# Node passes d and c: result stores moved from the GpSimd queue to the Sync queue; load/store order on Sync in the edge passes

A Trainium2 kernel in raw Bass, reviewed for correctness before it was run.

## The reference

~~~python
import numpy as np
import jax
import jax.numpy as jnp
def _softmax(x, axis=-1):
    return jax.nn.softmax(x, axis=axis)
def _gelu(x):
    return jax.nn.gelu(x, approximate=True)
def _silu(x):
    return jax.nn.silu(x)
def _sigmoid(x):
    return jax.nn.sigmoid(x)
def _layernorm(x, axis=-1, eps=1e-05):
    m = jnp.mean(x, axis=axis, keepdims=True)
    v = jnp.var(x, axis=axis, keepdims=True)
    return (x - m) / jnp.sqrt(v + eps)
def _scatter_add(tgt, idx, src, axis=0):
    return tgt.at[idx].add(src)
def _segment_sum(src, seg, n):
    return jax.ops.segment_sum(src, seg, n)
kernel_name = 'mk_gnn_preln_d2_gnn_r64_2a3422'
def setup_inputs(seed: int=0):
    np.random.seed(seed)
    _w = jnp.asarray
    def _rec_inputs():
        import jax
        import jax.numpy as jnp
        _gk = jax.random.key(seed)
        x = -0.0003713 + 1 * jax.random.normal(jax.random.fold_in(_gk, 1), (100000, 128), jnp.float32)
        src = jax.random.randint(jax.random.fold_in(_gk, 2), (50000,), 0, 100000, jnp.int32)
        dst = jax.random.randint(jax.random.fold_in(_gk, 3), (50000,), 0, 100000, jnp.int32)
        _o = jnp.argsort(dst, stable=True)
        src = src[_o]
        dst = dst[_o]
        edge_weight = jax.random.uniform(jax.random.fold_in(_gk, 12), (50000,), jnp.float32, 0.0, 0.999998)
        return (x, src, dst, edge_weight)
    x, src, dst, edge_weight = _rec_inputs()
    def _L0_gnn_setup():
        import jax, jax.numpy as jnp
        import numpy as np
        NEG_SLOPE = 0.2
        EPS = 1e-16
        N_NODES = 100000
        N_EDGES = 25000
        CHANNELS = 128
        M_LAYERS = 3
        def _gat_conv(x, src, dst, W, a_src, a_dst, b, n_nodes):
            h = x @ W
            s = h @ a_src
            d = h @ a_dst
            e = s[src] + d[dst]
            e = jnp.where(e > 0, e, NEG_SLOPE * e)
            e_max = jax.ops.segment_max(e, dst, num_segments=n_nodes)
            e_max = jnp.where(jnp.isfinite(e_max), e_max, 0.0)
            w = jnp.exp(e - e_max[dst])
            denom = jax.ops.segment_sum(w, dst, num_segments=n_nodes)
            alpha = w / (denom[dst] + EPS)
            out = jax.ops.segment_sum(alpha[:, None] * h[src], dst, num_segments=n_nodes)
            return out + b
        key = jax.random.key(seed)
        k1, k2, k3, k4, k5 = jax.random.split(key, 5)
        x = jax.random.normal(k1, (N_NODES, CHANNELS), dtype=jnp.float32)
        edge_index = jax.random.randint(k2, (2, N_EDGES), 0, N_NODES, dtype=jnp.int64)
        Ws = jax.random.normal(k3, (M_LAYERS, CHANNELS, CHANNELS), dtype=jnp.float32) / np.sqrt(CHANNELS)
        att_src = jax.random.normal(k4, (M_LAYERS, CHANNELS), dtype=jnp.float32) / np.sqrt(CHANNELS)
        att_dst = jax.random.normal(k5, (M_LAYERS, CHANNELS), dtype=jnp.float32) / np.sqrt(CHANNELS)
        bias = jnp.zeros((M_LAYERS, CHANNELS), dtype=jnp.float32)
        return {'x': x, 'edge_index': edge_index, 'Ws': Ws, 'att_src': att_src, 'att_dst': att_dst, 'bias': bias}
    _L0_gnn_all = _L0_gnn_setup()
    _L0_gnn_in = {k: v for k, v in _L0_gnn_all.items() if k in ('Ws', 'att_src', 'att_dst', 'bias')}
    del _L0_gnn_all
    def _L1_gnn_setup():
        import jax, jax.numpy as jnp
        import numpy as np
        N = 50000
        E = 12500
        D = 128
        def _glorot(key, shape):
            fan_in = shape[0]
            return jax.random.normal(key, shape, dtype=jnp.float32) * (1.0 / np.sqrt(fan_in))
        def _gnn_layer(edge_index, x, edge_attr, norm, We, be, Wn, bn):
            src, dst = (edge_index[0], edge_index[1])
            parts = [x[src], x[dst]]
            if edge_attr is not None:
                parts.append(edge_attr)
            e = jax.nn.relu(jnp.concatenate(parts, axis=-1) @ We + be)
            msg = e * norm[:, None] if norm is not None else e
            agg = jax.ops.segment_sum(msg, dst, num_segments=x.shape[0])
            x_new = jax.nn.relu(jnp.concatenate([x, agg], axis=-1) @ Wn + bn)
            return (x_new, e)
        key = jax.random.key(seed)
        ks = jax.random.split(key, 16)
        inp = {'edge_index': jax.random.randint(ks[0], (2, E), 0, N, dtype=jnp.int64), 'z': jax.random.normal(ks[1], (N, D), dtype=jnp.float32), 'norm': jax.random.uniform(ks[2], (E,), dtype=jnp.float32), 'We0': _glorot(ks[3], (2 * D, D)), 'be0': jnp.zeros((D,), jnp.float32), 'Wn0': _glorot(ks[4], (2 * D, D)), 'bn0': jnp.zeros((D,), jnp.float32), 'We1': _glorot(ks[5], (3 * D, D)), 'be1': jnp.zeros((D,), jnp.float32), 'Wn1': _glorot(ks[6], (2 * D, D)), 'bn1': jnp.zeros((D,), jnp.float32), 'We2': _glorot(ks[7], (3 * D, D)), 'be2': jnp.zeros((D,), jnp.float32), 'Wn2': _glorot(ks[8], (2 * D, D)), 'bn2': jnp.zeros((D,), jnp.float32)}
        return inp
    _L1_gnn_all = _L1_gnn_setup()
    _L1_gnn_in = {k: v for k, v in _L1_gnn_all.items() if k in ('We0', 'be0', 'Wn0', 'bn0', 'We1', 'be1', 'Wn1', 'bn1', 'We2', 'be2', 'Wn2', 'bn2')}
    del _L1_gnn_all
    return {'x': x, 'src': src, 'dst': dst, 'edge_weight': edge_weight, 'L0_gnn_Ws': _L0_gnn_in['Ws'], 'L0_gnn_att_src': _L0_gnn_in['att_src'], 'L0_gnn_att_dst': _L0_gnn_in['att_dst'], 'L0_gnn_bias': _L0_gnn_in['bias'], 'L1_gnn_We0': _L1_gnn_in['We0'], 'L1_gnn_be0': _L1_gnn_in['be0'], 'L1_gnn_Wn0': _L1_gnn_in['Wn0'], 'L1_gnn_bn0': _L1_gnn_in['bn0'], 'L1_gnn_We1': _L1_gnn_in['We1'], 'L1_gnn_be1': _L1_gnn_in['be1'], 'L1_gnn_Wn1': _L1_gnn_in['Wn1'], 'L1_gnn_bn1': _L1_gnn_in['bn1'], 'L1_gnn_We2': _L1_gnn_in['We2'], 'L1_gnn_be2': _L1_gnn_in['be2'], 'L1_gnn_Wn2': _L1_gnn_in['Wn2'], 'L1_gnn_bn2': _L1_gnn_in['bn2']}
def reference(x, src, dst, edge_weight, L0_gnn_Ws, L0_gnn_att_src, L0_gnn_att_dst, L0_gnn_bias, L1_gnn_We0, L1_gnn_be0, L1_gnn_Wn0, L1_gnn_bn0, L1_gnn_We1, L1_gnn_be1, L1_gnn_Wn1, L1_gnn_bn1, L1_gnn_We2, L1_gnn_be2, L1_gnn_Wn2, L1_gnn_bn2):
    import jax
    import jax.numpy as jnp
    def _L0_gnn_ref(x, edge_index, Ws, att_src, att_dst, bias):
        import jax, jax.numpy as jnp
        import numpy as np
        NEG_SLOPE = 0.2
        EPS = 1e-16
        N_NODES = 100000
        N_EDGES = 25000
        CHANNELS = 128
        M_LAYERS = 3
        def _gat_conv(x, src, dst, W, a_src, a_dst, b, n_nodes):
            h = x @ W
            s = h @ a_src
            d = h @ a_dst
            e = s[src] + d[dst]
            e = jnp.where(e > 0, e, NEG_SLOPE * e)
            e_max = jax.ops.segment_max(e, dst, num_segments=n_nodes)
            e_max = jnp.where(jnp.isfinite(e_max), e_max, 0.0)
            w = jnp.exp(e - e_max[dst])
            denom = jax.ops.segment_sum(w, dst, num_segments=n_nodes)
            alpha = w / (denom[dst] + EPS)
            out = jax.ops.segment_sum(alpha[:, None] * h[src], dst, num_segments=n_nodes)
            return out + b
        n = x.shape[0]
        loop = jnp.arange(n, dtype=edge_index.dtype)
        src = jnp.concatenate([edge_index[0], loop])
        dst = jnp.concatenate([edge_index[1], loop])
        for m in range(Ws.shape[0]):
            x = x + jax.nn.sigmoid(_gat_conv(x, src, dst, Ws[m], att_src[m], att_dst[m], bias[m], n))
        return x
    def _L1_gnn_ref(edge_index, z, norm, We0, be0, Wn0, bn0, We1, be1, Wn1, bn1, We2, be2, Wn2, bn2):
        import jax, jax.numpy as jnp
        import numpy as np
        N = 50000
        E = 12500
        D = 128
        def _glorot(key, shape):
            fan_in = shape[0]
            return jax.random.normal(key, shape, dtype=jnp.float32) * (1.0 / np.sqrt(fan_in))
        def _gnn_layer(edge_index, x, edge_attr, norm, We, be, Wn, bn):
            src, dst = (edge_index[0], edge_index[1])
            parts = [x[src], x[dst]]
            if edge_attr is not None:
                parts.append(edge_attr)
            e = jax.nn.relu(jnp.concatenate(parts, axis=-1) @ We + be)
            msg = e * norm[:, None] if norm is not None else e
            agg = jax.ops.segment_sum(msg, dst, num_segments=x.shape[0])
            x_new = jax.nn.relu(jnp.concatenate([x, agg], axis=-1) @ Wn + bn)
            return (x_new, e)
        x, edge_attr = _gnn_layer(edge_index, z, None, norm, We0, be0, Wn0, bn0)
        x, edge_attr = _gnn_layer(edge_index, x, edge_attr, norm, We1, be1, Wn1, bn1)
        x, edge_attr = _gnn_layer(edge_index, x, edge_attr, norm, We2, be2, Wn2, bn2)
        return x
    edge_index = jnp.stack([src, dst])
    h = jnp.maximum(_layernorm(x, axis=-1), 0.0)
    x = x + _L0_gnn_ref(h, edge_index, L0_gnn_Ws, L0_gnn_att_src, L0_gnn_att_dst, L0_gnn_bias)
    h = jnp.maximum(_layernorm(x, axis=-1), 0.0)
    x = x + _L1_gnn_ref(edge_index, h, edge_weight, L1_gnn_We0, L1_gnn_be0, L1_gnn_Wn0, L1_gnn_bn0, L1_gnn_We1, L1_gnn_be1, L1_gnn_Wn1, L1_gnn_bn1, L1_gnn_We2, L1_gnn_be2, L1_gnn_Wn2, L1_gnn_bn2)
    return x
_drawn_inputs = setup_inputs
def setup_inputs(seed=0):
    import zlib
    import numpy as np
    out = dict(_drawn_inputs(seed))
    spreads = {'L0_gnn_bias': (0.0, 0.549),
     'L1_gnn_be0': (0.0, 0.8),
     'L1_gnn_bn0': (0.0, 0.8),
     'L1_gnn_be1': (0.0, 0.8),
     'L1_gnn_bn1': (0.0, 2.0),
     'L1_gnn_be2': (0.0, 2.0),
     'L1_gnn_bn2': (0.0, 2.0)}
    factors = {'edge_weight': 4.354,
     'L0_gnn_att_src': 6.411,
     'L0_gnn_att_dst': 55.159,
     'L1_gnn_We0': 3.938,
     'L1_gnn_We1': 3.498,
     'L1_gnn_We2': 3.83}
    for name, (base, spread) in spreads.items():
        noise = np.random.default_rng([zlib.crc32(name.encode()), seed]).standard_normal(out[name].shape)
        drawn = base * np.exp(spread * noise) if base else spread * noise
        out[name] = jnp.asarray(drawn.astype(out[name].dtype))
    for name, factor in factors.items():
        out[name] = (out[name] * factor).astype(out[name].dtype)
    return out
~~~

## The kernel before

This version passed the check below.

Parts that the change does not touch are left out, as marked.

~~~python
import numpy as np
import concourse.bass as bass
from concourse import mybir
from contextlib import ExitStack
N = 100000
E = 50000
C = 128
P = 128
U = 4
GE = -(-E // (P * U))
EP = GE * P * U
EF = E // (P * U)
ER = E - EF * P * U
NB = GE * U * 2
BJ = 7
BP = NB // BJ
ROWS = EP + NB + N
NODE0 = EP + NB
W0 = 132
GN = N // (P * U)
TAIL = N - GN * P * U
TP, TU = 80, 2
assert BP * BJ == NB and TP * TU == TAIL and BP <= P
LAYERS = 3
SKIP = 1 << 18
FAR = 1.0e30
EPS = 1e-5
SLOPE = 0.2
NF = 12
(DST, NORM, KEEP, CARRIED, SRCI, DSTI, OUTI, MAPI, MAPV) = range(9)
UE = 4
UD = 2
# ... lines 33 to 47 left out
def uses_before(since, slot):
    return len([g for g in range(since, since + GE) if g % UE == slot])
def pipeline(eng, groups, work, un, base=0, last_peeled=0):
    low = min(lag for lag, _ in work)
    work = [(lag - low, fn) for lag, fn in work]
# ... lines 53 to 76 left out
def build(nc, x, edges, edge_w, dst_rows, src_lookups, bnd_rows, bnd_cols, bnd_numbers, slot_numbers, node_numbers,
# ... lines 78 to 80 left out
    ALU, ACT = mybir.AluOpType, mybir.ActivationFunctionType
    V, S, T, Q = nc.vector, nc.scalar, nc.tensor, nc.gpsimd
    ds = bass.ds
    NT = GE * U
    def dram(name, shape, dt=f32):
        return nc.dram_tensor(name, shape, dt, kind="Internal").ap()
# ... lines 87 to 96 left out
    with ExitStack() as ctx:
        def sb(name, shape, dt=f32, c=None):
            return (c or ctx).enter_context(nc.sbuf_tensor(name, shape, dt))
        settled = {}
        in_phase = []
        def sem(name):
            in_phase.append(nc.alloc_semaphore(name=name))
# ... lines 104 to 108 left out
        def settle(eng):
            if eng.engine not in settled:
                settled[eng.engine] = nc.alloc_semaphore(name=f"settled_{len(settled)}")
# ... lines 112 to 114 left out
        banks = [ctx.enter_context(nc.psum_tensor(f"bank{k}", [P, U, P], f32)) for k in range(8)]
# ... lines 116 to 141 left out
        with ExitStack() as c1:
# ... lines 143 to 173 left out
            with nc.Block() as block:
# ... lines 175 to 283 left out
                def _(sp):
                    sp.wait_ge(s_dv, mark["cleared"])
                    with nc.allow_non_contiguous_dma("boundary numbers among padding"):
                        for to, of in edge_loads:
                            sp.dma_start(to, of).then_inc(s_el, 16)
                    for to, of in consts:
                        sp.dma_start(to, of).then_inc(s_cl, 16)
                    sp.wait_ge(s_dv, mark["masks"])
                    sp.dma_start(bmasks.rearrange("g r e -> g (r e)"),
# ... lines 293 to 317 left out
        def norm_vector_b(v, z, t, n, p, u):
# ... lines 319 to 321 left out
            V.scalar_tensor_tensor(out=t["sc"][0:p, 3, 0:u], in0=t["mv"][0:p, 0:u, 0], scalar=-1.0,
                                   in1=t["sc"][0:p, 2, 0:u], op0=ALU.mult, op1=ALU.mult).then_inc(z["shift"], 1)
        def norm_scalar_b(a, z, t, rows, to, n, p, u):
            a.wait_ge(z["shift"], n)
            for k in range(u):
                last = S.activation(to[0:p, k, 0:C], rows[0:p, k, :], ACT.Relu,
                                    bias=t["sc"][0:p, 3, k:k + 1], scale=t["sc"][0:p, 2, k:k + 1])
            last.then_inc(z["done"], 1)
        def shape_of(g):
            return (TP, TU) if g.i is None and g.c - g.base == GN else (P, U)
        def node_rows(t, g, first=0):
            p, u = shape_of(g)
            return t[ds(g.at(P * U) + first, p * u), :].rearrange("(p u) c -> p u c", p=p)
        def slot_rows(t, g):
            return t[ds(g.at(P * U), P * U), :].rearrange("(p u) c -> p u c", p=P)
        def norm_pass(name, groups, load_from, store_to, width, un, peeled, numbers=None):
# ... lines 338 to 340 left out
            with ExitStack() as c2:
# ... lines 342 to 346 left out
                with nc.Block() as block:
                    @block.sync
                    def _(sp):
                        if numbers:
                            sp.dma_start(num[:, :], node_numbers).then_inc(z_nc, 16)
                            sp.dma_start(tnum[0:TP, :], tail_numbers).then_inc(z_nc, 16)
                        def load(g):
                            p, u = shape_of(g) if numbers else (P, U)
                            sp.wait_ge(z["done"], g.count())
                            settle(sp)
                            sp.dma_start(rows[g.slot][0:p, 0:u, :], load_from(g)).then_inc(z_ld[g.slot], 16)
                        pipeline(sp, groups, [(0, load)], un, last_peeled=peeled)
                    @block.gpsimd
                    def _(q):
                        q.sem_inc(z["done"], un)
                        def store(g):
                            p, u = shape_of(g) if numbers else (P, U)
                            q.wait_ge(z["done"], g.count(1 + un))
                            if numbers:
                                q.wait_ge(z_nx, g.count(2))
# ... lines 367 to 410 left out
        with ExitStack() as c2:
# ... lines 412 to 416 left out
            with nc.Block() as block:
                @block.sync
                def _(sp):
                    def load(g):
                        after_dma(sp, x_mp[g.slot], g, 16 * U)
                        settle(sp)
                        sp.dma_start(es[g.slot][:, :, :], records[ds(g.at(1), 1), :, :].rearrange(
                            "a p w -> (a p) w")).then_inc(x_es[g.slot], 16)
                    def store(g):
                        sp.wait_ge(x_gx[g.slot], g.uses(1, 16 * U))
                        settle(sp)
                        sp.dma_start(slot_rows(raw_rows, g), rows[g.slot][:, :, :]).then_inc(x_st[g.slot], 16)
                        sp.wait_ge(z["done"], g.count())
                        settle(sp)
                        sp.dma_start(slot_rows(own0, g), h[g.slot][:, :, :]).then_inc(x_st[g.slot], 16)
# ... lines 432 to 435 left out
                def _(q):
                    def first(g):
# ... lines 438 to 447 left out
                        for u in range(U):
                            q.indirect_dma_start(
# ... lines 450 to 452 left out
                                bounds_check=N * (W0 // 4) - 1, oob_is_err=False).then_inc(x_mp[b], 16)
                    pipeline(q, GE, [(0, first)], UE)
                    for k in range(UE):
                        q.wait_ge(x_mp[k], 16 * U * ((GE - k + UE - 1) // UE))
                @block.vector
                def _(v):
# ... lines 459 to 461 left out
                    def second(g):
                        norm_vector_b(v, z, t[g.slot], g.count(), P, U)
                    pipeline(v, GE, [(1, second), (0, first)], UE)
                @block.scalar
                def _(a):
                    def first(g):
                        norm_scalar_a(a, z, t[g.slot], g.count(), P, U)
                    def second(g):
                        after_dma(a, x_st[g.slot], g, 32)
                        norm_scalar_b(a, z, t[g.slot], rows[g.slot], h[g.slot], g.count(), P, U)
                    pipeline(a, GE, [(1, second), (0, first)], UE)
        end_phase()
        zb = norm_sems("boundary_norm")
        b_gx, b_st = sem("boundary_gathered"), sem("boundary_stored")
        with ExitStack() as c2:
# ... lines 477 to 480 left out
            with nc.Block() as block:
                @block.gpsimd
                def _(q):
                    for j in range(BJ):
# ... lines 485 to 488 left out
                    for j in range(BJ):
                        q.indirect_dma_start(
                            out=map_view, out_offset=bass.IndirectOffsetOnAxis(ap=bmapi[:, j:j + 1], axis=0),
                            in_=bmapv[:, j, :], in_offset=None,
                            bounds_check=N * (W0 // 4) - 1, oob_is_err=False).then_inc(b_st, 16)
                    q.wait_ge(zb["done"], 1)
                    settle(q)
                    q.dma_start(boundary_rows(own0, EP), hb[:, :, :]).then_inc(b_st, 16)
                    q.wait_ge(b_st, 16 * (BJ + 1))
# ... lines 498 to 505 left out
                    norm_scalar_b(a, zb, tbn, braw, hb, 1, BP, BJ)
        end_phase()
        d_ld, d_xl, d_st = sems("d_loaded", 4), sems("d_x_loaded", 4), [sems(f"d_stored{m}_", 2) for m in range(3)]
        d_t0, d_c0 = sem("d_transposed"), sem("d_copied")
        d_mm, d_sg, d_ad, d_tr, d_rw = (sems(f"d_{k}", 3) for k in ("product", "gate", "added", "back", "rows"))
        with ExitStack() as c2:
            rows = [sb(f"d_rows{k}", [P, U, C], f32, c2) for k in range(4)]
            xr = [sb(f"d_xr{k}", [P, U, C], f32, c2) for k in range(4)]
            xT = [[sb(f"d_xT{m}_{k}", [C, U, P], f32, c2) for k in range(2)] for m in range(4)]
            sg = [[sb(f"d_sg{m}_{k}", [C, U, P], f32, c2) for k in range(2)] for m in range(3)]
            ro = [[sb(f"d_ro{m}_{k}", [P, U, C], f32, c2) for k in range(2)] for m in range(3)]
            def node_out(m, g):
                return node_rows(mid_nodes, g) if m == 2 else node_rows(tables[m + 1], g, NODE0)
            with nc.Block() as block:
                @block.sync
                def _(sp):
                    def load(g):
                        p, u = shape_of(g)
                        sp.wait_ge(d_t0, g.count())
                        settle(sp)
                        sp.dma_start(rows[g.slot][0:p, 0:u, :], node_rows(tables[0], g)[:, :, 0:C])\
                          .then_inc(d_ld[g.slot], 16)
                        sp.wait_ge(d_rw[2], g.count())
                        settle(sp)
                        sp.dma_start(xr[g.slot][0:p, 0:u, :], node_rows(x, g)).then_inc(d_xl[g.slot], 16)
                    sp.sem_inc(d_t0, 4)
                    sp.sem_inc(d_rw[2], 4)
                    pipeline(sp, GN + 1, [(0, load)], 4, last_peeled=1)
                @block.gpsimd
                def _(q):
                    def store(m):
                        def fn(g):
                            p, u = shape_of(g)
                            k = g.slot % 2
                            q.wait_ge(d_rw[m], g.count(5 if m == 2 else 2))
                            settle(q)
                            q.dma_start(node_out(m, g), ro[m][k][0:p, 0:u, :]).then_inc(d_st[m][k], 16)
                        return fn
                    pipeline(q, GN + 1, [(m + 1, store(m)) for m in (2, 1, 0)], 4, last_peeled=1)
                    for m in range(3):
                        for k in range(2):
                            q.wait_ge(d_st[m][k], 16 * ((GN + 2 - k) // 2))
                @block.tensor
                def _(pe):
                    def enter(g):
                        p, u = shape_of(g)
                        pe.wait_ge(d_ld[g.slot], g.uses())
                        pe.wait_ge(d_c0, g.count())
                        for k in range(u):
                            last = T.transpose(banks[0][:, k, 0:p], rows[g.slot][0:p, k, :], ident[0:p, 0:p])
                        last.then_inc(d_t0, 1)
                    def product(m):
                        def fn(g):
                            p, u = shape_of(g)
                            pe.wait_ge(d_c0 if m == 0 else d_ad[m - 1], g.count(2 if m == 0 else 1))
                            pe.wait_ge(d_sg[m], g.count())
                            T.matmul(banks[1 + m][:, 0:u, 0:p], lhsT=gat_w[:, m, :],
                                     rhs=xT[m][g.slot % 2][:, 0:u, 0:p], start=True, stop=True)\
                             .then_inc(d_mm[m], 1)
                        return fn
                    def back(m):
                        def fn(g):
                            p, u = shape_of(g)
                            pe.wait_ge(d_ad[m], g.count())
                            pe.wait_ge(d_rw[m], g.count(1 if m < 2 else 4))
                            for k in range(u):
                                last = T.transpose(banks[4 + m][0:p, k, :], xT[m + 1][g.slot % 2][:, k, 0:p],
                                                   ident[:, :])
                            last.then_inc(d_tr[m], 1)
                        return fn
                    pipeline(pe, GN + 1, [(4, back(2)), (3, product(2)), (3, back(1)), (2, product(1)), (2, back(0)),
                              (1, product(0)), (0, enter)], 4, last_peeled=1)
                @block.scalar
                def _(a):
# ... lines 580 to 594 left out
                    def rows0(g):
                        p, u = shape_of(g)
                        k = g.slot % 2
                        after_part(a, d_st[0][k], g, 2)
                        a.wait_ge(d_tr[0], g.count())
                        S.activation(ro[0][k][0:p, 0:u, :], banks[4][0:p, 0:u, :], ACT.Copy).then_inc(d_rw[0], 1)
                    a.sem_inc(d_rw[0], 1)
                    pipeline(a, GN + 1, [(3, gate(2)), (2, gate(1)), (2, rows0), (1, gate(0)), (0, enter)], 4,
                             last_peeled=1)
                @block.vector
                def _(v):
                    v.sem_inc(d_rw[1], 1)
                    def add(m):
                        def fn(g):
# ... lines 609 to 614 left out
                    def rows_of(m):
                        def fn(g):
                            p, u = shape_of(g)
                            k = g.slot % 2
                            after_part(v, d_st[m][k], g, 2)
                            v.wait_ge(d_tr[m], g.count())
                            if m < 2:
                                V.tensor_copy(ro[m][k][0:p, 0:u, :], banks[4 + m][0:p, 0:u, :])\
                                 .then_inc(d_rw[m], 1)
                            else:
                                v.wait_ge(d_xl[g.slot], g.uses())
                                V.tensor_tensor(ro[m][k][0:p, 0:u, :], banks[4 + m][0:p, 0:u, :],
                                                xr[g.slot][0:p, 0:u, :], ALU.add).then_inc(d_rw[m], 1)
                        return fn
                    pipeline(v, GN + 1, [(4, rows_of(2)), (3, add(2)), (3, rows_of(1)), (2, add(1)),
                                         (1, add(0))], 4, last_peeled=1)
        end_phase()
        zc = norm_sems("c_norm")
        c_ld, c_st = sems("c_loaded", 8), [sems(f"c_stored{m}_", 2) for m in range(4)]
        c_t0, c_c0 = sem("c_transposed"), sem("c_copied")
        c_mm, c_re, c_tr, c_rw = (sems(f"c_{k}", 3) for k in ("product", "relu", "back", "rows"))
        with ExitStack() as c2:
            t = norm_tiles(c2, "c_norm", 8, U)
            rows = [sb(f"c_rows{k}", [P, U, C], f32, c2) for k in range(8)]
            zr = [sb(f"c_zr{k}", [P, U, C], f32, c2) for k in range(2)]
            zT = [[sb(f"c_zT{m}_{k}", [C, U, P], f32, c2) for k in range(2)] for m in range(4)]
            ro = [[sb(f"c_ro{m}_{k}", [P, U, C], f32, c2) for k in range(2)] for m in range(3)]
            with nc.Block() as block:
                @block.sync
                def _(sp):
                    sp.sem_inc(c_rw[2], 8)
                    def load(g):
                        p, u = shape_of(g)
                        sp.wait_ge(c_rw[2], g.count())
                        settle(sp)
                        sp.dma_start(rows[g.slot][0:p, 0:u, :], node_rows(mid_nodes, g)).then_inc(c_ld[g.slot], 16)
                    pipeline(sp, GN + 1, [(0, load)], 8, last_peeled=1)
                @block.gpsimd
                def _(q):
                    def store_norm(g):
                        p, u = shape_of(g)
                        q.wait_ge(zc["done"], g.count())
                        settle(q)
                        q.dma_start(node_rows(tables[3], g, NODE0), zr[g.slot % 2][0:p, 0:u, :])\
                         .then_inc(c_st[3][g.slot % 2], 16)
                    def store(m):
                        def fn(g):
                            p, u = shape_of(g)
                            k = g.slot % 2
                            q.wait_ge(c_rw[m], g.count(1 + 8 * (m == 2) + (m < 2)))
                            to = node_rows(out, g) if m == 2 else node_rows(tables[4 + m], g, NODE0)
                            settle(q)
                            q.dma_start(to, ro[m][k][0:p, 0:u, :]).then_inc(c_st[m][k], 16)
                        return fn
                    pipeline(q, GN + 1, [(5, store(2)), (4, store(1)), (3, store(0)), (1, store_norm)], 8,
                             last_peeled=1)
                    for m in range(4):
                        for k in range(2):
                            q.wait_ge(c_st[m][k], 16 * ((GN + 2 - k) // 2))
                @block.vector
                def _(v):
                    def first(g):
                        v.wait_ge(c_ld[g.slot], g.uses())
                        norm_vector_a(v, zc, t[g.slot], rows[g.slot], g.count(), *shape_of(g))
                    def second(g):
                        norm_vector_b(v, zc, t[g.slot], g.count(), *shape_of(g))
                    def rows_of(m):
                        def fn(g):
                            p, u = shape_of(g)
                            k = g.slot % 2
                            after_part(v, c_st[m][k], g, 2)
                            v.wait_ge(c_tr[m], g.count())
                            if m < 2:
                                V.tensor_copy(ro[m][k][0:p, 0:u, :], banks[4 + m][0:p, 0:u, :])\
                                 .then_inc(c_rw[m], 1)
                            else:
                                V.tensor_tensor(ro[m][k][0:p, 0:u, :], banks[4 + m][0:p, 0:u, :],
                                                rows[g.slot][0:p, 0:u, :], ALU.add).then_inc(c_rw[m], 1)
                        return fn
                    def enter(g):
                        p, u = shape_of(g)
                        v.wait_ge(c_t0, g.count())
                        V.tensor_copy(zT[0][g.slot % 2][:, 0:u, 0:p], banks[0][:, 0:u, 0:p]).then_inc(c_c0, 1)
                    v.sem_inc(c_c0, 1)
                    v.sem_inc(c_rw[0], 1)
                    v.sem_inc(c_rw[1], 1)
                    pipeline(v, GN + 1, [(5, rows_of(2)), (4, rows_of(1)), (3, rows_of(0)), (2, enter), (1, second),
                                         (0, first)], 8, last_peeled=1)
                @block.scalar
                def _(a):
                    for m in range(3):
                        a.sem_inc(c_re[m], 1)
                    def first(g):
                        norm_scalar_a(a, zc, t[g.slot], g.count(), *shape_of(g))
                    def second(g):
                        k = g.slot % 2
                        after_part(a, c_st[3][k], g, 2)
                        after(a, c_t0, g, 2)
                        norm_scalar_b(a, zc, t[g.slot], rows[g.slot], zr[k], g.count(), *shape_of(g))
                    def relu(m):
                        def fn(g):
# ... lines 716 to 719 left out
                        return fn
                    pipeline(a, GN + 1, [(4, relu(2)), (3, relu(1)), (2, relu(0)), (1, second), (0, first)], 8,
                             last_peeled=1)
                @block.tensor
                def _(pe):
                    def enter(g):
                        p, u = shape_of(g)
                        pe.wait_ge(zc["done"], g.count())
                        pe.wait_ge(c_c0, g.count())
                        for k in range(u):
                            last = T.transpose(banks[0][:, k, 0:p], zr[g.slot % 2][0:p, k, :], ident[0:p, 0:p])
                        last.then_inc(c_t0, 1)
                    def product(m):
# ... lines 733 to 740 left out
                    def back(m):
                        def fn(g):
                            p, u = shape_of(g)
                            pe.wait_ge(c_re[m], g.count(2))
                            pe.wait_ge(c_rw[m], g.count(1 if m < 2 else 8))
                            for k in range(u):
                                last = T.transpose(banks[4 + m][0:p, k, :], zT[m + 1][g.slot % 2][:, k, 0:p],
                                                   ident[:, :])
                            last.then_inc(c_tr[m], 1)
                        return fn
                    pipeline(pe, GN + 1, [(5, back(2)), (4, product(2)), (4, back(1)), (3, product(1)), (3, back(0)),
                                          (2, product(0)), (1, enter)], 8, last_peeled=1)
        end_phase()
        def own_of(l):
            return own0 if l == 0 else tables[l]
        e_es, e_gi, e_xd, e_gx, e_ex = (sems(f"e_{k}") for k in ("records", "lookups", "own", "gathered", "extra"))
        e_st, e_bs, e_lk = sems("e_stored"), sems("e_bstats_stored"), sems("e_lookups_stored")
# ... lines 758 to 769 left out
        def gather_group(q, g, l, t):
            b = g.slot
            q.wait_ge(e_gi[b], g.uses())
            settle(q)
            width = W0 if l == 0 else C
            for u in range(U):
                q.indirect_dma_start(out=t["xs"][b][:, u, 0:width], out_offset=None, in_=tables[l],
                                     in_offset=bass.IndirectOffsetOnAxis(ap=t["gi"][b][:, u:u + 1], axis=0),
                                     bounds_check=(N if l == 0 else ROWS) - 1, oob_is_err=False)\
# ... lines 779 to 810 left out
        def gat_pass(l):
# ... lines 812 to 816 left out
            with ExitStack() as c2:
                t = tiles_of(c2, f"g{l}", kinds)
                junk = sb(f"g{l}_junk", [P, 4 * U, P], f32, c2)
                final = "xo" if l == LAYERS - 1 else "xn"
                done = a_["sum"] if l == LAYERS - 1 else a_["rows"]
                since = base if l == LAYERS - 1 else 0
                def count_done(g, more=1):
                    return g.count(more - (base if l == LAYERS - 1 else 0))
                with nc.Block() as block:
                    @block.sync
                    def _(sp):
                        def load(g):
                            after(sp, a_["rows"], g, UE)
                            if l == LAYERS - 1 and (g.i is not None or g.c - base >= UE):
                                settle(sp)
                                sp.wait_ge(done, count_done(g, 1 - UE))
                            settle(sp)
                            load_group(sp, g, l, t)
                            if l == LAYERS - 1:
                                sp.dma_start(t["xr"][g.slot][:, :, :], slot_rows(raw_rows, g)).then_inc(e_ex[g.slot], 16)
                        def store(g):
                            b = g.slot
                            sp.wait_ge(a_["total"], g.count())
                            settle(sp)
                            sp.dma_start(bstats[:, ds(g.at(2 * U), 2 * U)].rearrange("k (r u) -> r k u", r=2),
                                         t["ml"][b][0:P:P - 1, :, :]).then_inc(e_bs[b], 16)
                            if l == 0:
                                sp.wait_ge(a_["lookup"], g.count())
                                settle(sp)
                                sp.dma_start(lookups[ds(g.at(1), 1), :, :].rearrange("a p u -> (a p) u"),
                                             t["li"][b][:, :]).then_inc(e_lk[b], 16)
                            sp.wait_ge(done, count_done(g))
                            to = mid_rows if l == LAYERS - 1 else tables[l + 1]
                            settle(sp)
                            sp.dma_start(slot_rows(to, g), t[final][b][:, :, :]).then_inc(e_st[b], 16)
                        pipeline(sp, GE, [(3, store), (0, load)], UE, base)
                        for k in range(UE):
                            end = Turn(None, base + GE - UE + (k - (base + GE - UE)) % UE, UE, base)
                            sp.wait_ge(e_bs[k], end.uses())
                            sp.wait_ge(e_st[k], end.uses())
                            if l == 0:
                                sp.wait_ge(e_lk[k], end.uses())
                    @block.gpsimd
                    def _(q):
                        pipeline(q, GE, [(0, lambda g: gather_group(q, g, l, t))], UE, base)
                    @block.tensor
                    def _(pe):
                        def aggregate(g):
                            b = g.slot
                            pe.wait_ge(a_["matrix"], g.count())
                            pe.wait_ge(a_["diagonal"], g.count())
                            after(pe, a_["columns"], g)
                            for u in range(U):
                                T.matmul(banks[4][:, u, :], lhsT=t["xs"][b][:, u, 0:C], rhs=t["S"][b][:, u, :],
                                         start=True, stop=False)
                                last = T.matmul(banks[4][:, u, :], lhsT=t["xd"][b][:, u, :], rhs=t["D"][b][:, u, :],
                                                start=False, stop=True)
                            last.then_inc(a_["aggregate"], 1)
                        def logit_rows(g):
                            pe.wait_ge(a_["logits"], g.count())
                            after(pe, a_["max"], g)
                            for u in range(U):
                                last = T.transpose(banks[2][:, u, :], t["ev"][g.slot][:, 0, u:u + 1].broadcast_to([P, P]),
# ... lines 880 to 896 left out
                        def product(g):
# ... lines 898 to 905 left out
                            last.then_inc(a_["product"], 1)
                        pipeline(pe, GE, [(2, aggregate), (1, logit_rows), (0, enter), (1, sums), (2, product)], UE, base)
                    @block.scalar
                    def _(a):
# ... lines 910 to 925 left out
                        def diagonal(g):
# ... lines 927 to 930 left out
                            last.then_inc(a_["diagonal"], 1)
                        pipeline(a, GE, [(2, columns), (1, weights), (0, half), (2, tanh), (1, diagonal)], UE, base)
                    @block.vector
                    def _(v):
                        def maxima(g):
# ... lines 936 to 938 left out
                            v.wait_ge(a_["logit_rows"], g.count())
                            settle(v)
                            for u in range(U):
                                last = V.tensor_tensor_reduce(
# ... lines 943 to 950 left out
                        def enter(g):
# ... lines 952 to 963 left out
                            for u in range(U):
                                for k, (row, vec, to) in enumerate((
# ... lines 966 to 968 left out
                                    last = V.tensor_tensor_reduce(
                                        out=junk[:, k * U + u, :], in0=row[b][:, u, 0:C], in1=vec[:, l, :], scale=1.0,
                                        scalar=0.0, op0=ALU.mult, op1=ALU.add, accum_out=to)
                            last.then_inc(a_["dots"], 1)
                            v.wait_ge(a_["same"], g.count())
# ... lines 974 to 999 left out
                        def leave(g):
# ... lines 1001 to 1009 left out
                            if l == LAYERS - 1:
                                v.wait_ge(e_ex[b], g.uses(since=base))
                                v.wait_ge(a_["rows"], g.count())
                                V.tensor_tensor(t["xo"][b][:, :, :], t["xn"][b][:, :, :], t["xr"][b][:, :, :], ALU.add)\
                                 .then_inc(a_["sum"], 1)
                        pipeline(v, GE, [(1, maxima), (0, enter), (1, alpha), (2, leave)], UE, base)
        n_ = {k: sem(f"net_{k}") for k in (
            "dst_rows", "boundary", "own", "matrix", "src_t", "src_c", "own_t", "own_c", "edge", "edge_relu",
            "edge_t", "edge_c", "aggregate", "columns", "node", "rows", "exported", "sum")}
        n_ea, n_es, n_sc = sems("n_edge_feats_loaded"), sems("n_edge_feats_stored"), sems("n_scattered")
        def net_pass(l):
            L = LAYERS + l
# ... lines 1022 to 1032 left out
            with ExitStack() as c2:
                t = tiles_of(c2, f"n{l}", kinds)
                with nc.Block() as block:
                    @block.sync
                    def _(sp):
                        def load(g):
                            b = g.slot
                            aft(sp, n_["rows"], g, UE)
                            if last_layer:
                                settle(sp)
                                after_dma(sp, n_sc[b], g, 16 * U, base)
                            settle(sp)
                            load_group(sp, g, L, t)
                            if l:
                                sp.dma_start(t["ea"][b][:, :, :], edge_feats[ds(g.at(1), 1), :, :].rearrange(
                                    "a c (u e) -> (a c) u e", u=U)).then_inc(n_ea[b], 16)
                            if last_layer:
                                sp.dma_start(t["xm"][b][:, :, :], slot_rows(mid_rows, g)).then_inc(e_ex[b], 16)
                        def store(g):
                            b = g.slot
                            if not last_layer:
                                sp.wait_ge(n_["edge_relu"], cnt(g))
                                settle(sp)
                                sp.dma_start(edge_feats[ds(g.at(1), 1), :, :].rearrange("a c (u e) -> (a c) u e", u=U),
                                             t["eT"][b][:, :, :]).then_inc(n_es[b], 16)
                                sp.wait_ge(n_["rows"], cnt(g))
                                settle(sp)
                                sp.dma_start(slot_rows(tables[L + 1], g), t["xn"][b][:, :, :]).then_inc(e_st[b], 16)
                        pipeline(sp, GE, [(3, store), (0, load)], UE, base)
                        if not last_layer:
                            for k in range(UE):
                                end = Turn(None, base + GE - UE + (k - (base + GE - UE)) % UE, UE, base)
                                sp.wait_ge(e_st[k], end.uses())
                                sp.wait_ge(n_es[k], end.uses(since=nbase))
                    @block.gpsimd
                    def _(q):
                        def scatter(g):
                            b = g.slot
                            q.wait_ge(n_["sum"], cnt(g, 1 - GE * l))
                            settle(q)
                            for u in range(U):
                                q.indirect_dma_start(
                                    out=out, out_offset=bass.IndirectOffsetOnAxis(
                                        ap=t["es"][b][:, u, OUTI:OUTI + 1].bitcast(i32), axis=0),
                                    in_=t["xo"][b][:, u, :], in_offset=None,
                                    bounds_check=N - 1, oob_is_err=False).then_inc(n_sc[b], 16)
                        work = [(0, lambda g: gather_group(q, g, L, t))]
                        pipeline(q, GE, work + ([(3, scatter)] if last_layer else []), UE, base)
                        if last_layer:
                            for k in range(UE):
                                end = Turn(None, base + GE - UE + (k - (base + GE - UE)) % UE, UE, base)
                                q.wait_ge(n_sc[k], end.uses(1, 16 * U, since=base))
                    @block.tensor
                    def _(pe):
                        def aggregate(g):
                            b = g.slot
# ... lines 1089 to 1138 left out
                        def own_columns(g):
# ... lines 1140 to 1143 left out
                            last.then_inc(n_["own_t"], 1)
                        pipeline(pe, GE, [(2, aggregate), (1, edge), (0, enter), (1, edge_rows), (2, node),
                                          (0, own_columns)], UE, base)
                    @block.scalar
# ... lines 1148 to 1208 left out
        def boundary_pass(L):
# ... lines 1210 to 1212 left out
            W = C + 1 if gat else C
# ... lines 1214 to 1219 left out
            with ExitStack() as c2:
# ... lines 1221 to 1239 left out
                with nc.Block() as block:
                    @block.sync
                    def _(sp):
                        with nc.allow_non_contiguous_dma("statistics by partition"):
                            for to, of in loads:
                                sp.dma_start(to, of).then_inc(b_["loaded"], 16)
                        if not ends:
                            if L == LAYERS - 1:
                                sp.wait_ge(zn["done"], 1)
                                settle(sp)
                                sp.dma_start(boundary_rows(tables[L + 1], EP), nrm[:, :, :]).then_inc(b_["stored"], 16)
                            else:
                                sp.wait_ge(b_["new"], at["new"] + 1)
                                settle(sp)
                                sp.dma_start(boundary_rows(tables[L + 1], EP), new[:, :, :]).then_inc(b_["stored"], 16)
                            sp.wait_ge(b_["stored"], at["stored"] + 16)
                    @block.gpsimd
# ... lines 1257 to 1401 left out
_RUNS = "x edges edge_w dst_rows src_lookups bnd_rows bnd_cols bnd_numbers slot_numbers node_numbers tail_numbers " \
# ... lines 1403 to 1440 left out
def kernel(**inputs):
# ... lines 1442 to 1447 left out
    for name in _RUNS:
        a = laid[name]
        arrays[f"in_{name}_dram"] = a
        args.append(nc.dram_tensor(f"in_{name}_dram", a.shape, _mybir.dt.from_np(a.dtype), kind="ExternalInput").ap())
    args.append(nc.dram_tensor("out_0_dram", (N, C), _mybir.dt.from_np(np.dtype("float32")), kind="ExternalOutput").ap())
# ... lines 1453 to 1456 left out
~~~

## The change

The two node passes (the d phase and the c phase) issued loads from Sync and stores from GpSimd. The change issues both from Sync in one software pipeline, with the stores lagging the loads far enough that the loads still run ahead and GpSimd no longer has to generate descriptors for these stores. In the gat and net edge passes, each trip now issues the load of the new group before the stores of the group three back, so a prefetch does not wait behind a store's semaphores.

~~~diff
--- before.py
+++ after.py
@@ -529,23 +529,20 @@
                         settle(sp)
                         sp.dma_start(xr[g.slot][0:p, 0:u, :], node_rows(x, g)).then_inc(d_xl[g.slot], 16)
                     sp.sem_inc(d_t0, 4)
                     sp.sem_inc(d_rw[2], 4)
-                    pipeline(sp, GN + 1, [(0, load)], 4, last_peeled=1)
-                @block.gpsimd
-                def _(q):
                     def store(m):
                         def fn(g):
                             p, u = shape_of(g)
                             k = g.slot % 2
-                            q.wait_ge(d_rw[m], g.count(5 if m == 2 else 2))
-                            settle(q)
-                            q.dma_start(node_out(m, g), ro[m][k][0:p, 0:u, :]).then_inc(d_st[m][k], 16)
+                            sp.wait_ge(d_rw[m], g.count(5 if m == 2 else 2))
+                            settle(sp)
+                            sp.dma_start(node_out(m, g), ro[m][k][0:p, 0:u, :]).then_inc(d_st[m][k], 16)
                         return fn
-                    pipeline(q, GN + 1, [(m + 1, store(m)) for m in (2, 1, 0)], 4, last_peeled=1)
+                    pipeline(sp, GN + 1, [(0, load)] + [(m + 2, store(m)) for m in (2, 1, 0)], 4, last_peeled=1)
                     for m in range(3):
                         for k in range(2):
-                            q.wait_ge(d_st[m][k], 16 * ((GN + 2 - k) // 2))
+                            sp.wait_ge(d_st[m][k], 16 * ((GN + 2 - k) // 2))
                 @block.tensor
                 def _(pe):
                     def enter(g):
                         p, u = shape_of(g)
@@ -647,31 +644,28 @@
                         p, u = shape_of(g)
                         sp.wait_ge(c_rw[2], g.count())
                         settle(sp)
                         sp.dma_start(rows[g.slot][0:p, 0:u, :], node_rows(mid_nodes, g)).then_inc(c_ld[g.slot], 16)
-                    pipeline(sp, GN + 1, [(0, load)], 8, last_peeled=1)
-                @block.gpsimd
-                def _(q):
                     def store_norm(g):
                         p, u = shape_of(g)
-                        q.wait_ge(zc["done"], g.count())
-                        settle(q)
-                        q.dma_start(node_rows(tables[3], g, NODE0), zr[g.slot % 2][0:p, 0:u, :])\
+                        sp.wait_ge(zc["done"], g.count())
+                        settle(sp)
+                        sp.dma_start(node_rows(tables[3], g, NODE0), zr[g.slot % 2][0:p, 0:u, :])\
                          .then_inc(c_st[3][g.slot % 2], 16)
                     def store(m):
                         def fn(g):
                             p, u = shape_of(g)
                             k = g.slot % 2
-                            q.wait_ge(c_rw[m], g.count(1 + 8 * (m == 2) + (m < 2)))
+                            sp.wait_ge(c_rw[m], g.count(1 + 8 * (m == 2) + (m < 2)))
                             to = node_rows(out, g) if m == 2 else node_rows(tables[4 + m], g, NODE0)
-                            settle(q)
-                            q.dma_start(to, ro[m][k][0:p, 0:u, :]).then_inc(c_st[m][k], 16)
+                            settle(sp)
+                            sp.dma_start(to, ro[m][k][0:p, 0:u, :]).then_inc(c_st[m][k], 16)
                         return fn
-                    pipeline(q, GN + 1, [(5, store(2)), (4, store(1)), (3, store(0)), (1, store_norm)], 8,
+                    pipeline(sp, GN + 1, [(-2, load), (5, store(2)), (4, store(1)), (3, store(0)), (1, store_norm)], 8,
                              last_peeled=1)
                     for m in range(4):
                         for k in range(2):
-                            q.wait_ge(c_st[m][k], 16 * ((GN + 2 - k) // 2))
+                            sp.wait_ge(c_st[m][k], 16 * ((GN + 2 - k) // 2))
                 @block.vector
                 def _(v):
                     def first(g):
                         v.wait_ge(c_ld[g.slot], g.uses())
@@ -848,9 +842,9 @@
                             sp.wait_ge(done, count_done(g))
                             to = mid_rows if l == LAYERS - 1 else tables[l + 1]
                             settle(sp)
                             sp.dma_start(slot_rows(to, g), t[final][b][:, :, :]).then_inc(e_st[b], 16)
-                        pipeline(sp, GE, [(3, store), (0, load)], UE, base)
+                        pipeline(sp, GE, [(0, load), (3, store)], UE, base)
                         for k in range(UE):
                             end = Turn(None, base + GE - UE + (k - (base + GE - UE)) % UE, UE, base)
                             sp.wait_ge(e_bs[k], end.uses())
                             sp.wait_ge(e_st[k], end.uses())
@@ -1057,9 +1051,9 @@
                                              t["eT"][b][:, :, :]).then_inc(n_es[b], 16)
                                 sp.wait_ge(n_["rows"], cnt(g))
                                 settle(sp)
                                 sp.dma_start(slot_rows(tables[L + 1], g), t["xn"][b][:, :, :]).then_inc(e_st[b], 16)
-                        pipeline(sp, GE, [(3, store), (0, load)], UE, base)
+                        pipeline(sp, GE, [(0, load), (3, store)], UE, base)
                         if not last_layer:
                             for k in range(UE):
                                 end = Turn(None, base + GE - UE + (k - (base + GE - UE)) % UE, UE, base)
                                 sp.wait_ge(e_st[k], end.uses())
~~~

## The check

The check is the build for the chip, then a run in the instruction-level simulator with its race detector on. The run must end, and the outputs must be finite and agree with the reference within bounds. The ways it can end:

A. it passes
B. a data race: two accesses to the same memory (SBUF, PSUM or DRAM) that nothing orders, a PSUM bank conflict among them
C. a semaphore race: a wait that different increments can meet, or an increment or clear that is not ordered with a wait and can change what the wait sees
D. deadlock or hang: instructions wait on each other for ever, whether the build finds the cycle, the simulator stops, or the run times out
E. NaN or inf turns up in an output or on the way
F. wrong values: finite, but they differ from the reference by more than the check allows
G. a read of memory that was never written or still holds another tile's data, or an access out of bounds
H. the build refuses the kernel: no space, an operand or instruction that the hardware rules do not allow, or a check of the builder such as low-precision accumulation
I. the chip stops the program with an error

## The review, before the run

The change leaves arithmetic, shapes, tiles and banks alone. The risks are a cycle through the single in-order Sync stream, a lost implicit ordering, and `pipeline` with larger lags.

**Count convention.** `d_rw[2]` starts at 4 and the store of g waits `g.count(5)`, so `count(m)` is g+m with default 1. All wait values are carried over unchanged.

**d phase, deadlock.** Sync trip c runs load(c), store2(c-4), store1(c-3), store0(c-2).
- load(c) first waits `d_t0`, preset to 4, for the transpose of c-4. It then waits `d_rw[2]`, preset to 4, for rows2(c-4).
- rows2(c-4) needs PE `back(2)` of c-4. PE must first finish its previous trip, which ends at enter(c-1), and load(c-1) is already issued.
- Through `after_part(..., 2)` the chain needs store2(c-6), store1(c-6) and, via ScalarE's rows0(c-3) ahead of gate0(c-2), store0(c-5).
- Before load(c), Sync has issued store2 up to c-5, store1 up to c-4 and store0 up to c-3. All are covered.
- The stores of trip c need engine work of trip c ahead of PE's enter(c), so they need loads only up to c-1. There is no cycle.
- Start-up: load(4) waits rows2(0), which needs loads 0 to 3 and no store.

**c phase, deadlock.** `(-2, load)` normalises to load(c), store2(c-7), store1(c-6), store0(c-5), store_norm(c-3).
- load(c) waits rows2(c-8), since `c_rw[2]` is preset to 8. VectorE reaches that in its trip c-3.
- The chain needs store2(c-10), store1(c-10), store0(c-9) and store_norm(c-7). Issued by then are c-8, c-7, c-6 and c-4.
- store_norm(c-3) needs ScalarE second(c-3), which waits store_norm(c-5), `c_t0` of c-5 and VectorE trip c-2. The stores behind those are issued earlier. There is no cycle.

**Buffers in flight.**
- `ro` and `zr` have two slots. Their writers wait the store semaphore of g-2, so one semaphore never has two DMAs in flight. The Trainium skill's DMA page warns about that sharing.
- `rows` and `xr` reuse is still gated by `d_t0`, `d_rw[2]` and `c_rw[2]`.
- Each moved store keeps its wait, `settle` and DMA sequence.

**Final waits.** GN is 195, so there are 196 groups. `16 * ((GN + 2 - k) // 2)` gives 98 stores for both k, which is right. Sync now drains them before the block ends. Later GpSimd gathers rely on the block boundary, as they already do for the tables that `gat_pass` stores from Sync.

**Tail.** The tail group's shape needs `g.i is None`, and `last_peeled=1` is kept. Stores of that group fall in trips after the loads end.

**Lags.** The largest lag is 4 with un=4, which PE already uses in d, and 7 with un=8. The body of `pipeline` is not shown, but 7 stays below the unroll.

**Edge passes, swapped order.** Where stores exist, store(c-4) runs in trip c-1 under either order. Sync has therefore seen `total`, `lookup` (l = 0) and `done` of c-4 before load(c) in gat, and `edge_relu` and `rows` of c-4 in net.
- Only the incidental wait on c-3 is lost.
- The loads fill `es`, `gi`, `xd`, `b2`, `fm`, `ea`, `xr` or `xm`. The stores read `ml`, `li`, `xn`, `xo` or `eT`. These are disjoint tiles.
- In the last gat layer `xr` has its own wait, `sp.wait_ge(done, count_done(g, 1 - UE))`.
- In the last net layer `store` does nothing, so the order there is unchanged.
- `edge_feats` is read at row c and written at row c-3.

**DMA rules.** The moved stores are float32 to float32 plain copies, which the skill's DMA page allows on the hardware-generated path. Descriptor counts are far below its limit.

**Least trusted place.** In `net_pass`, a hidden reader of slot c-4 (perhaps behind `exported`) might finish after `rows` of c-4 and have been covered only by the wait on c-3. The last layer runs without any store waits on Sync, which argues against it. Sync's register use with 40 dynamic DMAs per c-phase body is the other small unknown.

A 86%, B 5%, C 2%, D 4%, E 0.5%, F 0.5%, G 0.5%, H 1%, I 0.5%.

Forecast: A

## The result

The version passed the check.

## Why

The run shows only that the version passes. The reasons below are read from the code. They take `pipeline` to run its list in order each trip, each entry acting on the group its lag behind. The pass agrees with that but does not prove it.

**d phase, one in-order stream.** Sync trip c runs load(c), store2(c-4), store1(c-3), store0(c-2), from `[(0, load)] + [(m + 2, store(m)) for m in (2, 1, 0)]`. The dangerous wait is `sp.wait_ge(d_rw[2], g.count())` in the load. With `sp.sem_inc(d_rw[2], 4)` it asks for rows2(c-4).

In code order the holder chain runs as follows.
- VectorE's rows2(c-4) comes after its add0(c-2).
- add0(c-2) needs gate0(c-2), which ScalarE issues after rows0(c-3).
- rows0(c-3) waits through `after_part(a, d_st[0][k], g, 2)` for store0(c-5).
- rows2 and rows1 of c-4 wait in the same way for store2(c-6) and store1(c-6).

When Sync reaches load(c) it has already issued store0(c-3), store1(c-4) and store2(c-5). All three cover the chain, with spare trips.

Two slips would have closed a cycle (not run).
- With store0 at lag 5, store0(c-5) would stand after load(c) in the same trip, while load(c) waits for a result that needs it.
- With the old lags m + 1 and the stores listed before the load, store0(c-1) would stand before load(c). Its back0(c-1) is on PE after enter(c), which needs load(c).

**c phase.** `(-2, load)` makes the lags 0, 7, 6, 5 and 3. load(c) asks for rows2(c-8), because `sp.sem_inc(c_rw[2], 8)` gives eight free loads. That chain needs store2(c-10), store1(c-10), store0(c-9) and store_norm(c-7). Sync has by then issued c-8, c-7, c-6 and c-4.

The stores of trip c need VectorE and ScalarE work of their trip c-2, so they need loads only up to c-3.

**Two-slot tiles.** `ro` and `zr` are rewritten only after `after_part(..., 2)` on the same slot's store semaphore. The increments still come one per store, now from Sync alone. Each store keeps its wait and its `settle`. Had a moved store lost its `d_rw` or `c_rw` wait, it could have read a tile still being written (not run).

**End of phase.** There are 196 groups, so each slot gets 98 stores. `16 * ((GN + 2 - k) // 2)` gives 16 · 98 for both k. The wait moved to Sync with the stores, so the block still cannot end with one in flight.

**Edge passes.** Only the order within a trip changed. store(c-4) belongs to trip c-1 either way, so wherever `store` does anything (it is empty in the last net layer) Sync has passed its waits on c-4 before load(c). What disappears is an incidental wait on c-3. The load keeps its own guard, `after(sp, a_["rows"], g, UE)` in gat and `aft(sp, n_["rows"], g, UE)` in net. As far as the printed lines and the semaphore names show (the body of `load_group` is left out), the loaded tiles are not the tiles that the stores read. In the last gat layer the load also waits `done`, which covers the reader of `xr`.

**Not settled.** The printed lines do not show every reader of the edge-pass slots. That the waits on c-4 cover them all rests on the race detector's silence. The run also does not say whether the change saves time.

## On a chip

The pass shows that order and values hold in the simulator; it gives no timing on silicon. The Trainium skill's DMA page states that transfers issued from Sync and from GpSimd share the same 16 engines, so any gain from moving the node stores would have to come from issue and descriptor cost, and no chip run is shown.

## The review in hindsight

The forecast was right. The deciding step was to write out both node pipelines by trip and compare what each load's wait needs with what Sync had already issued: "Before load(c), Sync has issued store2 up to c-5, store1 up to c-4 and store0 up to c-3." Those counts hold on a second reading, and so do the c-phase ones.

One argument was weaker than it looked. On the edge passes the review says "The last layer runs without any store waits on Sync, which argues against it." The last net layer does skip `store`, but its load carries `after_dma(sp, n_sc[b], g, 16 * U, base)`, a wait on the scatter of c-4, and that scatter follows `n_["sum"]`. So that layer has a further guard besides `rows`. It says little about whether `edge_relu` and `rows` of c-4 are enough in the other layers. The place was still fairly named as the least trusted, and the run came back clean.

## What to carry to other kernels

When two queues are merged into one in-order stream, write down for each wait in the stream what it needs from that same stream, and check that those items are issued earlier. Lags must be small enough that a store which frees a slot comes before the load that depends on the freed slot, and large enough that a store placed ahead of a load does not need that load. When entries within a trip are swapped, list the waits that only happened to come first, and check that each load has its own guard for the slot it overwrites.
